# A change to a kernel

A Trainium2 kernel in raw Bass. Each change is traced through the code before it is run; then its result is given, and at the end why.

## The inputs

From the reference program:

~~~python
kernel_name = 'mk_lm_tower_d1_tok_ids768_r4_5d402c'
~~~

The reference program's inputs, by name, type and shape:

~~~text
x: int32 [2, 1024]
mask_BS_f1_0: float32 [2, 1024]
L0_tok_W3: float32 [64, 5, 3]
L0_tok_W5: float32 [64, 5, 5]
L0_tok_W7: float32 [64, 5, 7]
L0_tok_ln_gamma: float32 [192]
L0_tok_ln_beta: float32 [192]
L0_attn_qkv_w: float32 [2304, 192]
L0_attn_qkv_b: float32 [2304]
L0_attn_proj_w: float32 [192, 768]
L0_attn_proj_b: float32 [192]
L0_ffn_gumbel_weights: float32 [3]
L0_ffn_n1l_g: float32 [192]
L0_ffn_n1l_b: float32 [192]
L0_ffn_n1s_g: float32 [192]
L0_ffn_n1s_b: float32 [192]
L0_ffn_w_qkv: float32 [192, 576]
L0_ffn_w_proj: float32 [192, 192]
L0_ffn_b_proj: float32 [192]
L0_ffn_n2l_g: float32 [192]
L0_ffn_n2l_b: float32 [192]
L0_ffn_n2s_g: float32 [192]
L0_ffn_n2s_b: float32 [192]
L0_ffn_w_fc1: float32 [192, 768]
L0_ffn_b_fc1: float32 [768]
L0_ffn_w_fc2: float32 [768, 192]
L0_ffn_b_fc2: float32 [192]
~~~

## The kernel

This version passes the check below. Parts that the changes do not touch are left out, as marked.

~~~python
from contextlib import ExitStack
import concourse.bass as bass
from concourse import mybir
F32 = mybir.dt.float32
F32R = mybir.dt.float32r
BF16 = mybir.dt.bfloat16
I32 = mybir.dt.int32
ALU = mybir.AluOpType
ACT = mybir.ActivationFunctionType
AX = mybir.AxisListType
P = 128
B = 2
S = 1024
N = B * S
C = 192
CH = C - P
TB = N // P
KB = S // P
HALF = S // 2
H = 12
D1 = 64
D2 = 16
PAIRS = H // 2
MROW = 96
KC = MROW + 2
CONV_ROWS = 99
# ... lines 27 to 30 left out
NROT = 3
NP = 4
def tower(nc, a, out):
    with ExitStack() as ctx:
        def sb(name, shape, dt=F32):
            return ctx.enter_context(nc.sbuf_tensor(name, shape, dt))
        def sem(name):
            return ctx.enter_context(nc.semaphore(name))
        PS = ctx.enter_context(nc.psum_tensor("PS", [P, 8, HALF], F32))
# ... lines 40 to 42 left out
        HT = sb("HT", [P, TB, C])
        XAh = sb("XAh", [P, N], F32R)
        XAl = sb("XAl", [P, N], F32R)
        XC = sb("XC", [P, N], F32R)
        BIG = sb("BIG", [P, 12288])
        QK = sb("QK", [P, 8 * S], F32R)
        PA = sb("PA", [P, 6 * S])
        TQ = sb("TQ", [P, S])
        HH = sb("HH", [P, S], F32R)
        LL = sb("LL", [P, S], F32R)
        V1 = sb("V1", [P, B, KB, P])
        WRAW = sb("WRAW", [P, 2, 3, P])
        WH = sb("WH", [P, 2, 3, P], F32R)
        WL = sb("WL", [P, 2, 3, P], F32R)
        WP1 = sb("WP1", [P, 2, PAIRS, C])
        WP2 = sb("WP2", [MROW, B, 2, C])
        MZ = sb("MZ", [P, 2, KB, P], BF16)
        MC = sb("MC", [P, 2, KB])
        DEN = sb("DEN", [P, HALF])
        REC = sb("REC", [P, HALF])
        ORAW = sb("ORAW", [P, HALF])
# ... lines 64 to 73 stand in the diff
        qks = sb("qks", [P, 1])
        bvc = sb("bvc", [P, PAIRS])
        maskc = sb("maskc", [P, TB])
# ... lines 77 to 79 left out
        rows = sb("rows", [P, 5, C])
        bias1 = sb("bias1", [P, C])
        bias2 = sb("bias2", [P, B, C])
        biasM = sb("biasM", [P, B, C])
# ... lines 84 to 87 left out
        def q2_of(u):
            return QK[:, (4 + u % 2) * S:(5 + u % 2) * S]
        def k2_of(u):
            return QK[:, (6 + u % 2) * S:(7 + u % 2) * S]
# ... lines 92 to 95 left out
        def prob(i):
            return PA[:, (i % NP) * S:(i % NP + 1) * S]
        def psum_of(u):
# ... lines 99 to 105 stand in the diff
        HB = BIG[:, 3072:3072 + 3 * FB * HALF].rearrange("p (e m n) -> p e m n", e=3, m=FB)
        V2S = V1[:, 0, :, :].rearrange("p a b -> p (a b)")[:, 0:3 * KB * V2W].rearrange("p (u t d) -> p u t d", u=3, t=KB)
        O2U = [x[0:MROW, :].bitcast(F32).rearrange("p (g n) -> p g n", g=2) for x in (XAh, XAl)]
        R2 = [x.rearrange("p (b n) -> p b n", b=B) for x in (XC[0:MROW, :].bitcast(F32), BIG[0:MROW, 7168:9216])]
        O2 = BIG[0:MROW, 3072:3072 + 4 * S].rearrange("p (g b n) -> p g b n", g=2, b=B)
# ... lines 111 to 113 left out
        W2R = BIG[:, 9408:9408 + 6 * C]
        W2h = QK[:, 6 * S:6 * S + 6 * C]
        W2l = [QK[:, 6 * S + 6 * C:6 * S + 9 * C], WL[:, :, :, :].rearrange("p a b c -> p (a b c)")[:, 0:3 * C]]
# ... lines 117 to 123 stand in the diff
        RD = nc.dram_tensor("RD", [2, B, H // 2, S], F32, kind="Internal").ap()
        phase_done = sem("phase_done")
        loads = sem("loads")
        dve_step = sem("dve_step")
        act_step = sem("act_step")
        pool_step = sem("pool_step")
        consts = sem("consts")
# ... lines 131 to 136 stand in the diff
        xt_high = sem("xt_high")
        xt_t = sem("xt_t")
        xt_low = sem("xt_low")
# ... lines 140 to 144 left out
        rowmax = sem("rowmax")
# ... lines 146 to 148 left out
        rot_done = sem("rot_done")
        pv_done = sem("pv_done")
        psum_step = sem("psum_step")
        o_copied = sem("o_copied")
        rec_done = sem("rec_done")
        ot_done = sem("ot_done")
# ... lines 155 to 158 left out
        proj_ready = sem("proj_ready")
        proj_used = sem("proj_used")
# ... lines 161 to 179 left out
        def barrier(eng, name):
            nphase[name] = nphase.get(name, 0) + 1
# ... lines 182 to 187 stand in the diff
        def unit_tiles(j, var):
            t = []
# ... lines 190 to 207 left out
        START = [PRO, PRO + BODY0 - BODY, PRO + BODY0 + (PAIRS - 2) * BODY]
        tile_no = [{key_of(t): START[var] + n for n, t in enumerate(t for j in range(4) for t in unit_tiles(j, var))}
                   for var in (FIRST, MID, LAST)]
        R1 = START[LAST] + len(tile_no[LAST])
# ... lines 212 to 219 left out
        VBLK = [range(0, 3), range(3, 6), range(6, 8)]
# ... lines 221 to 224 left out
        def _(sp):
            for dst, src in [(PA[0:CONV_ROWS, 0:N].bitcast(I32), a["windows"]), (PA[0:CONV_ROWS, N:N + C], a["convw"]),
                             (vocab[:, :], a["vocab"]), (maskc[:, :], a["mask"]), (identF[:, :], a["ident"]),
                             (gcols[:, :, :, :, :].rearrange("p a b c d -> p (a b c d)"), a["gcols"]),
                             (qks[:, :], a["qks"]), (bvc[:, :], a["bvc"]), (b1c[:, :], a["b1c"]),
                             (WP1[:, :, :, :].rearrange("p a b c -> p (a b c)"), a["wp1"]),
                             (WP2[:, 0, :, :].rearrange("p b c -> p (b c)"), a["wp2"]),
# ... lines 232 to 239 stand in the diff
                sp.wait_ge(ll_done, nth)
                mb, mc = moved_b[k % 2], moved_c[k % 2]
                for dst, src, sem_ in [(q_of(k)[0:D1], HH[0:D1], mb), (q_of(k)[D1:P], LL[0:D1], mb),
                                       (k_of(k)[0:D1], HH[D1:P], mb), (k_of(k)[D1:P], HH[D1:P], mb),
                                       (q2_of(k)[0:D1], HH[0:D1], mc), (k2_of(k)[0:D1], LL[D1:P], mc)]:
                    sp.dma_start(dst.bitcast(F32), src.bitcast(F32)).then_inc(sem_, 16)
# ... lines 246 to 260 left out
                    move(j, nth)
            body1(0, FIRST)
# ... lines 263 to 272 stand in the diff
                for part in range(2):
                    sp.dma_start(k3_of(k)[2 * D2 * part:2 * D2 * part + 2 * D2].bitcast(F32),
                                 KD[b, h, D2 * part:D2 * part + D2].unsqueeze(0).broadcast_to([2, D2, S]))\
                        .then_inc(loaded3[k % 3], 16)
            for n, (m, b) in enumerate(M2):
                sp.wait_ge(q2_high, 2 * n + 2)
                sp.wait_ge(q2_low, 2 * n + 2)
                dst = (QD if m < 2 else KD)[b, 6 * (m % 2):6 * (m % 2) + 6]
                sp.dma_start(dst[:, 0:D2, :], HS[n % 2][0:MROW].bitcast(F32)).then_inc(q2_stored[n % 2], 16)
# ... lines 282 to 333 left out
            for i in range(2):
                sp.wait_ge(o2_stored[i], 64 * (H + 1))
            gather(1, 3, 6)
            sums(1)
            sp.dma_start(PA[:, 4 * FB * C:4 * FB * C + 2 * F], a["wfc1"]).then_inc(w_loaded, 16)
            sp.wait_ge(w_loaded, 32)
# ... lines 340 to 347 stand in the diff
            sp.wait_ge(stored, 16 * TB)
            barrier(sp, "sp")
        @block.gpsimd
        def _(pool):
            nc.gpsimd.memset(ones[:, :], 1.0).then_inc(consts, 1)
            nc.gpsimd.memset(MZ[:, :, :, :], 0.0).then_inc(consts, 1)
            pool.wait_ge(loads, 16 * 13)
            nc.gpsimd.tensor_scalar(WP2[:, 1, :, :], WP2[:, 0, :, :], gw[0:MROW, 0:1], None, ALU.mult).then_inc(pool_step, 1)
            nc.gpsimd.tensor_scalar(bias2[:, 1, :], rows[:, 3, :], gw[:, 0:1], None, ALU.mult).then_inc(pool_step, 1)
# ... lines 357 to 364 stand in the diff
                    u = 4 * p + j
                    for i in range(1, KB):
                        pool.wait_ge(rot_done, number(var, p, (j, "C", 1, i)) + 1)
                        if i == 1:
                            pool.wait_ge(rec_done, 4 * u + 4)
                            nc.gpsimd.tensor_tensor(psum_of(j), prob(0), prob(1), ALU.add).then_inc(psum_step, 1)
                        else:
                            pool.wait_ge(psum_step, NP + 7 * u + i - 1)
                            nc.gpsimd.tensor_tensor(psum_of(j), prob(i), psum_of(j), ALU.add).then_inc(psum_step, 1)
            body1(0, FIRST)
# ... lines 375 to 392 stand in the diff
                stage_v(u % 2, u // 2, u)
            def body2(it, last):
# ... lines 395 to 400 left out
            body2(H // 3 - 1, True)
            pool.wait_ge(w_loaded, 48)
            w = PA[:, 0:FB * C]
# ... lines 404 to 411 stand in the diff
            act.wait_ge(loads, 16 * 13)
            for t in range(TB):
# ... lines 414 to 439 stand in the diff
            def t_half(k, hh, hcol, n):
                take(n)
                nc.scalar.activation(TQ[:, HALF * hh:HALF * hh + HALF], rotT[k % NROT], ACT.Identity,
                                     scale=qks[:, 0:1], bias=qkbs[:, hcol:hcol + 1]).then_inc(rot_done, 1)
            def v_tile(k, b, part, n):
                take(n)
                blk = VBLK[part]
                nc.scalar.activation(V1[:, b, blk[0]:blk[-1] + 1, :].rearrange("p t d -> p (t d)"),
                                     rotT[k % NROT][:, 0:P * len(blk)], ACT.Copy).then_inc(rot_done, 1)
# ... lines 449 to 489 left out
            def copy_o(u):
                act.wait_ge(pv_done, NP + KB * (u + 1))
                act.wait_ge(ot_done, 2 * u + 2)
                nc.scalar.activation(ORAW[:, :], psO, ACT.Copy).then_inc(o_copied, 1)
            body1(0, FIRST)
            with act.Fori(1, PAIRS - 1) as p:
# ... lines 496 to 507 stand in the diff
                    if hh == 0 and n >= 2:
                        act.wait_ge(q2_stored[n % 2], 32 * (n // 2))
                    nc.scalar.activation(HS[n % 2][0:MROW, HALF * hh:HALF * hh + HALF], PS[0:MROW, (2 * n + hh) % 4, :],
                                         ACT.Identity, scale=0.25 if m < 2 else 1.0).then_inc(q2_high, 1)
# ... lines 512 to 521 left out
            def body2(it, last):
                for j in range(6):
                    u = 6 * it + j
                    k = ROT2 * j + PRO2
                    for i in range(KB):
                        if i == 7:
                            if not (last and j == 5):
                                for hh in range(2):
                                    act.wait_ge(rot_ready, base + it * 6 * ROT2 + k + 1)
                                    nc.scalar.activation(q3_of(j + 1)[MROW:MROW + 2, HALF * hh:HALF * hh + HALF],
                                                         rotT[k % NROT][MROW:MROW + 2, :], ACT.Copy).then_inc(rot_done, 1)
                                    k += 1
                        for hh in range(2):
                            act.wait_ge(rot_ready, base + it * 6 * ROT2 + k + 1)
                            if hh == 0:
                                act.wait_ge(pv_done, PV1 - NP + KB * u + i + 1)
                            nc.scalar.activation(prob(i)[:, HALF * hh:HALF * hh + HALF], rotT[k % NROT], ACT.Exp)\
                                .then_inc(rot_done, 1)
                            k += 1
# ... lines 541 to 550 stand in the diff
                    for m in range(FB):
                        act.wait_ge(fc1_ready, nh + 1)
# ... lines 553 to 559 left out
        def _(dve):
            cnt = [0]
            def link(ins):
                cnt[0] += 1
                ins.then_inc(dve_step, 1)
                dve.wait_ge(dve_step, cnt[0])
# ... lines 566 to 593 stand in the diff
            nc.vector.tensor_scalar(E, PA[0:CONV_ROWS, 0:N].bitcast(I32), vocab[0:CONV_ROWS, 0:1], None, ALU.is_equal)\
                .then_inc(conv_in, 1)
            link(nc.vector.tensor_copy(identB[:, :], identF[:, :]))
            dve.wait_ge(pool_step, 5)
            for i, heads, ch in ((1, HKEEP[1] * D2, KEEP[1]), (2, HKEEP[2] * D2, KEEP[2])):
                w = WP2[0:heads, 1, 0, 0:ch]
                note(nc.vector.scalar_tensor_tensor(out=w, in0=WP2[0:heads, 0, 0, 0:ch], scalar=gw[0:heads, i:i + 1], in1=w,
                                                    op0=ALU.mult, op1=ALU.add))
                for bias, r in ((bias2, 3), (biasM, 4)):
# ... lines 603 to 645 stand in the diff
                nc.vector.tensor_copy(WH[:, :, :, :], WRAW[:, :, :, :]).then_inc(wh_done, 1)
                dve.wait_ge(wh_done, 2 * p + 2)
                nc.vector.tensor_tensor(WL[:, :, :, :], WRAW[:, :, :, :], WH[:, :, :, :].bitcast(F32), ALU.subtract)\
                    .then_inc(wl_done, 1)
            def parts(u, n):
                dve.wait_ge(rot_done, n + 1)
                nc.vector.tensor_copy(HH[:, :], TQ[:, :]).then_inc(hh_done, 1)
# ... lines 653 to 723 left out
                body1(p, MID)
            body1(PAIRS - 1, LAST)
# ... lines 726 to 752 stand in the diff
                    if hh == 0 and n >= 2:
                        dve.wait_ge(q2_stored[n % 2], 32 * (n // 2))
                    s = slice(HALF * hh, HALF * hh + HALF)
                    nc.vector.scalar_tensor_tensor(out=LS[n % 2][0:MROW, s], in0=PS[0:MROW, (2 * n + hh) % 4, :],
                                                   scalar=0.25 if m < 2 else 1.0, in1=HS[n % 2][0:MROW, s].bitcast(F32),
                                                   op0=ALU.mult, op1=ALU.subtract).then_inc(q2_low, 1)
# ... lines 759 to 804 left out
            Zh, Zl = QK[0:MROW, 4 * F:5 * F], QK[0:MROW, 5 * F:6 * F]
            link(nc.vector.tensor_copy(Mh, raw))
# ... lines 807 to 831 stand in the diff
            barrier(dve, "dve")
        @block.tensor
# ... lines 834 to 858 stand in the diff
            def a_tile(k, b, hd, hh):
                for c, (x, w, r) in enumerate(CHUNKS):
                    mm = pe.matmul(rotT[k % NROT], w[:, r, hd, :], x[:, S * b + HALF * hh:S * b + HALF * hh + HALF],
                                   start=(c == 0), stop=(c == len(CHUNKS) - 1))
                mm.then_inc(rot_ready, 1)
            def v_tile(k, b, part):
                for x_, t in enumerate(VBLK[part]):
                    for c, (x, w, r) in enumerate(CHUNKS):
                        mm = pe.matmul(rotT[k % NROT][:, P * x_:P * x_ + P], x[:, S * b + P * t:S * b + P * t + P],
                                       w[:, r, 2, :], start=(c == 0), stop=(c == len(CHUNKS) - 1))
                mm.then_inc(rot_ready, 1)
            def m_tile(k, j, hh):
                for i in range(4):
                    mm = pe.matmul(rotT[k % NROT][:, P * i:P * i + P], MZ[:, j % 2, 4 * hh + i, :], identB[:, :],
                                   start=True, stop=True)
                mm.then_inc(rot_ready, 1)
            def b_tile(q, k_, i, n):
                pe.wait_ge(rowmax, n - 1)
                for hh in range(2):
                    mm = pe.matmul(scoreB[i % 2][:, hh, :], q[:, P * i:P * i + P], k_[:, HALF * hh:HALF * hh + HALF],
# ... lines 879 to 884 stand in the diff
                a_tile(n, 0, n // 2, n % 2)
            for part in range(3):
# ... lines 887 to 889 left out
            for i in range(KB):
                if i < 2:
                    for hh in range(2):
                        mm = pe.matmul(scoreB[i % 2][:, hh, :], q_of(0)[:, P * i:P * i + P],
# ... lines 894 to 903 left out
            def pv(j, i, u):
# ... lines 905 to 907 left out
                for lo in range(2):
                    half = lo if odd == 0 else 1 - lo
                    mm = pe.matmul(psO[D1 * lo:D1 * lo + D1, :], V1[:, b, i, D1 * odd:D1 * odd + D1],
# ... lines 911 to 964 left out
            def pv_wait(j, i, p, var):
                pe.wait_ge(rot_done, number(var, p, (j, "C", 1, i)) + 1)
# ... lines 967 to 970 left out
            pv_wait(3, KB - 1, PAIRS - 1, LAST)
            pv(3, KB - 1, 4 * PAIRS - 1)
# ... lines 973 to 994 stand in the diff
                m, b = M2[n // 2]
                if n >= 4:
                    pe.wait_ge(q2_low, n - 3)
                for c, (x, w, o) in enumerate(CH2):
                    mm = pe.matmul(PS[0:MROW, n % 4, :], w[:, o + MROW * m:o + MROW * m + MROW],
                                   x[:, S * b + HALF * (n % 2):S * b + HALF * (n % 2) + HALF], start=(c == 0), stop=(c == 4))
                mm.then_inc(q2_ready, 1)
            for t in range(TB):
                if t >= 4:
                    pe.wait_ge(q2_high, 16 + t - 3)
                for c, (x, w, o) in enumerate(CH2):
                    mm = pe.matmul(PS[:, 4 + t % 4, 0:C], x[:, P * t:P * t + P], w[:, o + 2 * C:o + 3 * C],
# ... lines 1007 to 1013 stand in the diff
                    pe.wait_ge(loaded3[n // KB], LOADS3)
                b_tile(q3_of(n // KB), k3_of(n // KB), n % KB, KB * UB + n)
            pe.wait_ge(mz_ready, UB + 2)
            pe.wait_ge(q2_high, 16 + TB)
            for hh in range(2):
                m_tile(hh, 0, hh)
            pe.wait_ge(rot_done, R1 + PRO2)
            def pv2(j, i, u):
# ... lines 1022 to 1024 left out
                for g in range(4):
                    mm = pe.matmul(psO[32 * g:32 * g + V2W, 0:256], V2S[:, j % 3, i, :], prob(i)[:, 256 * g:256 * g + 256],
                                   start=(i == 0), stop=(i == KB - 1))
                mm.then_inc(pv_done, 1)
            def body2(it, last):
                base = R1 + it * 6 * ROT2
                for j in range(6):
                    u = 6 * it + j
                    k = ROT2 * j + PRO2
                    for i in range(KB):
# ... lines 1035 to 1046 left out
                        for hh in range(2):
                            pe.wait_ge(rot_done, base + k - NROT + 1)
                            mm = pe.matmul(rotT[k % NROT], k3_of(j)[0:KC, P * i:P * i + P],
# ... lines 1050 to 1060 left out
                pe.wait_ge(rot_done, base + kk[1] + 1)
# ... lines 1062 to 1065 left out
            body2(H // 3 - 1, True)
            pe.wait_ge(rowmax, KB * 2 * UB)
            pe.wait_ge(o2_copied, 2 * H + 1)
# ... lines 1069 to 1087 stand in the diff
            HALFW = [(XAh[0:MROW], Mh[0:MROW], 0), (XAl[0:MROW], Mh[0:MROW], 0), (XAh[0:MROW], Ml[0:MROW], 0)]
            THIRD = [(XAh[0:MROW], Zh, 0), (XAl[0:MROW], Zh, 0), (XAh[0:MROW], Zl, 0)]
            pe.wait_ge(pool_step, 5 + 3)
            nh = 0
            for g in range(4):
                evals = [0] if g < 2 else [0, 1, 2]
                for e in evals:
                    chunks = (FULL, HALFW, THIRD)[e]
                    for m in range(FB):
                        if nh >= 4:
                            pe.wait_ge(fc1_used, nh - 3)
                        for c, (x, w, o) in enumerate(chunks):
                            mm = pe.matmul(PS[:, nh % 4, :], w[:, o + P * m:o + P * m + P], x[:, HALF * g:HALF * g + HALF],
# ... lines 1101 to 1129 left out
    for at in (0, 64):
# ... lines 1131 to 1148 left out
    for s_, n_ in ((1, "n1"), (2, "n2")):
# ... lines 1150 to 1185 left out
~~~

## The check

Each version is built for the chip and then run in the instruction-level simulator with its race detector on. The run must end, and the outputs must be finite and agree with the reference within bounds. A version can fail by a data race, a semaphore race, a deadlock, NaN or inf, wrong values, a read of memory that it has not written, or a refusal by the build. The simulator fills memory that was never written with NaN and refuses most reads of bytes that still belong to an earlier tile.

## Change 1, to the kernel above

~~~diff
--- before.py
+++ after.py
@@ -64,10 +64,11 @@
         identF = sb("identF", [P, P])
         identB = sb("identB", [P, P], BF16)
         ones = sb("ones", [P, D1])
-        STAT = sb("STAT", [P, TB, 6])
-        MV = sb("MV", [P, TB, 2])
-        SD = sb("SD", [P, TB])
-        RS = sb("RS", [P, TB])
+        STAT = sb("STAT", [P, 5, TB, 6])
+        MV = sb("MV", [P, 5, TB, 2])
+        SD = sb("SD", [P, 5, TB])
+        RS = sb("RS", [P, 5, TB])
+        NB = sb("NB", [P, 5, TB])
         gcols = sb("gcols", [P, 3, B, 2, 2])
         qkb = sb("qkb", [P, 2])
         qkbs = sb("qkbs", [P, 2])
@@ -99,7 +100,7 @@
             return PA[:, (NP + u % 2) * S:(NP + 1 + u % 2) * S]
         OT = BIG[:, :].rearrange("p (b h x n) -> p b h x n", b=B, h=PAIRS, x=2)
         Y = BIG[:, 0:TB * C].rearrange("p (t c) -> p t c", t=TB)
-        NT = BIG[:, TB * C:TB * C + TB * 2 * P].rearrange("p (t c) -> p t c", t=TB)
+        NT = [BIG[:, o:o + TB * 2 * P].rearrange("p (t c) -> p t c", t=TB) for o in (TB * C, TB * C, 7168)]
         V2W = D2 + 1
         V2 = BIG[:, 6144:6144 + B * KB * H * V2W].rearrange("p (b t h d) -> p b t h d", b=B, t=KB, h=H)
         O2S = [BIG[:, 9600 + 256 * i:9856 + 256 * i] for i in range(2)]
@@ -117,7 +118,11 @@
         HS = [HH[:, :], PA[:, 4 * S:5 * S].bitcast(F32R)]
         LS = [LL[:, :], PA[:, 5 * S:6 * S].bitcast(F32R)]
         M2 = [(m, b) for m in (0, 2, 1, 3) for b in range(B)]
-        XS = V1[:, :, :, :].rearrange("p b t d -> p (b t d)")
+        def xs(stage, g, c):
+            at = PA[:, 4 * S:6 * S] if stage == 0 else V1[:, :, :, :].rearrange("p b t d -> p (b t d)")
+            return at[:, (2 * (g % 2) + c) * HALF:(2 * (g % 2) + c + 1) * HALF]
+        def xbank(stage, g, c):
+            return PS[:, (4 if stage else 0) + 2 * (g % 2) + c, :]
         QD = nc.dram_tensor("QD", [B, H, 2 * D2, S], F32, kind="Internal").ap()
         KD = nc.dram_tensor("KD", [B, H, 2 * D2, S], F32, kind="Internal").ap()
         OD = nc.dram_tensor("OD", [B, H, V2W, S], F32, kind="Internal").ap()
@@ -131,6 +136,12 @@
         conv_in = sem("conv_in")
         conv_out = sem("conv_out")
         h0_ready = sem("h0_ready")
+        bias_ready = sem("bias_ready")
+        rs_ready = sem("rs_ready")
+        norm_done = sem("norm_done")
+        affine_done = sem("affine_done")
+        twice_done = sem("twice_done")
+        ht_ready = sem("ht_ready")
         var_ready = sem("var_ready")
         std_ready = sem("std_ready")
         tr_done = sem("tr_done")
@@ -182,6 +193,13 @@
             eng.drain().then_inc(phase_done, 1)
             eng.wait_ge(phase_done, 5 * nphase[name])
         block = ctx.enter_context(nc.Block())
+        LN = [(HT, HT, 1e-12), (HT, NT[0], 1e-5), (HT, Y, 1e-5), (Y, NT[1], 1e-5), (Y, NT[2], 1e-5)]
+        DOUBLE = [(0, 0), (0, 1), (1, 0), (0, 2), (1, 1), (0, 3), (1, 2), (1, 3)]
+        ITEMS = [[(j, g) for j, g in DOUBLE], [(2 + j, g) for j, g in DOUBLE], [(4, g) for g in range(4)]]
+        ITEM0 = [0, 8, 16]
+        TAKE = [{4: [0], 6: [1], 7: [2, 3]}, {4: [0], 6: [1], 7: [2, 3]}, {1: [0], 2: [1], 3: [2, 3]}]
+        def normed(stage, j, g):
+            return 4 * (ITEM0[stage] + ITEMS[stage].index((j, g)) + 1)
         BSLOT = [0, 0, 1, 2, 2, 2, 1, 0]
         PRO = 9
         FIRST, MID, LAST = range(3)
@@ -232,8 +250,6 @@
                              (gw[:, :], a["gw"].partition_broadcast(P)),
                              (rows[:, :, :], a["rows"].partition_broadcast(P))]:
                 sp.dma_start(dst, src).then_inc(loads, 16)
-            barrier(sp, "sp")
-            barrier(sp, "sp")
             sp.dma_start(WRAW[:, :, :, :].rearrange("p a b c -> p (a b c)"), a["w1"][0]).then_inc(raw1, 16)
             sp.dma_start(qkb[:, :], a["qkb"][0]).then_inc(raw1, 16)
             def move(k, nth):
@@ -263,10 +279,8 @@
             with sp.Fori(1, PAIRS - 1) as p:
                 body1(p, MID)
             body1(PAIRS - 1, LAST)
-            barrier(sp, "sp")
-            barrier(sp, "sp")
+            sp.wait_ge(norm_done, normed(1, 3, 3))
             sp.dma_start(W2R, a["w2qkv"]).then_inc(w_loaded, 16)
-            barrier(sp, "sp")
             def load3(b, h, k):
                 sp.dma_start(q3_of(k)[0:4 * D2].bitcast(F32), QD[b, h].unsqueeze(0).broadcast_to([2, 2 * D2, S]))\
                     .then_inc(loaded3[k % 3], 16)
@@ -340,8 +354,6 @@
             reciprocals_out(1)
             reciprocals_in(1)
             sp.dma_start(PA[:, 0:FB * C], a["wfc2"]).then_inc(w_loaded, 16)
-            barrier(sp, "sp")
-            barrier(sp, "sp")
             for t in range(TB):
                 sp.wait_ge(fc2_used, t + 1)
                 sp.dma_start(out[P * t:P * t + P, :], HT[:, t, :]).then_inc(stored, 16)
@@ -357,8 +369,35 @@
             nc.gpsimd.tensor_scalar(biasM[:, 1, :], rows[:, 4, :], gw[:, 0:1], None, ALU.mult).then_inc(pool_step, 1)
             nc.gpsimd.tensor_copy(bias2[:, 0, :], rows[:, 3, :]).then_inc(pool_step, 1)
             nc.gpsimd.tensor_copy(biasM[:, 0, :], rows[:, 4, :]).then_inc(pool_step, 1)
-            barrier(pool, "pool")
-            barrier(pool, "pool")
+            pool.wait_ge(pool_step, 5)
+            for i in range(2):
+                nc.gpsimd.memset(q2_of(i)[D1:P].bitcast(F32), 0.0).then_inc(consts, 1)
+                nc.gpsimd.memset(k2_of(i)[D1:P].bitcast(F32), 0.0).then_inc(consts, 1)
+            pool.wait_ge(consts, 6)
+            for i in range(2):
+                nc.gpsimd.memset(k2_of(i)[MROW:MROW + 2].bitcast(F32), 1.0).then_inc(consts, 1)
+            pool.wait_ge(consts, 8)
+            naff = [0]
+            def affine(g):
+                pool.wait_ge(norm_done, normed(0, 0, g))
+                blocks = HT[:, 4 * g:4 * g + 4, :]
+                for r, op in ((0, ALU.mult), (1, ALU.add)):
+                    naff[0] += 1
+                    nc.gpsimd.tensor_tensor(blocks, blocks, rows[:, r, :].unsqueeze(1).broadcast_to([P, 4, C]), op)\
+                        .then_inc(affine_done, 1)
+                    pool.wait_ge(affine_done, naff[0])
+            def twice(stage, j, g):
+                pool.wait_ge(norm_done, normed(stage, j, g))
+                blocks = NT[stage][:, 4 * g:4 * g + 4, :]
+                nc.gpsimd.tensor_copy(blocks[:, :, C:2 * P], blocks[:, :, P:C]).then_inc(twice_done, 1)
+            for j, g in ITEMS[0]:
+                if j == 0:
+                    affine(g)
+                else:
+                    twice(0, 1, g)
+            pool.wait_ge(bias_ready, 1)
+            nc.gpsimd.tensor_tensor(HT[:, :, :], HT[:, :, :], bias1[:, :].unsqueeze(1).broadcast_to([P, TB, C]), ALU.add)\
+                .then_inc(ht_ready, 1)
             pool.sem_inc(psum_step, NP)
             def body1(p, var):
                 for j in range(4):
@@ -375,18 +414,24 @@
             with pool.Fori(1, PAIRS - 1) as p:
                 body1(p, MID)
             body1(PAIRS - 1, LAST)
-            barrier(pool, "pool")
+            pool.wait_ge(norm_done, normed(1, 2, 0))
+            pool.wait_ge(psum_step, NP + 7 * 2 * H)
             for i in range(3):
                 nc.gpsimd.memset(q3_of(i)[D1:P].bitcast(F32), 0.0).then_inc(consts, 1)
                 nc.gpsimd.memset(k3_of(i)[D1:P].bitcast(F32), 0.0).then_inc(consts, 1)
-            pool.wait_ge(consts, 4 + 6)
+            pool.wait_ge(consts, 8 + 6)
             for i in range(3):
                 nc.gpsimd.memset(k3_of(i)[MROW:MROW + 2].bitcast(F32), 1.0).then_inc(consts, 1)
-            barrier(pool, "pool")
-            barrier(pool, "pool")
+            pool.wait_ge(consts, 8 + 9)
+            for g in range(4):
+                twice(1, 3, g)
+            pool.wait_ge(tr_done, 8)
             nc.gpsimd.memset(V2[:, :, :, :, D2:V2W], 1.0).then_inc(consts, 1)
             pool.wait_ge(q2_high, 16 + TB)
-            pool.wait_ge(consts, 4 + 9 + 1)
+            pool.wait_ge(consts, 8 + 9 + 1)
+            for b in range(B):
+                nc.gpsimd.tensor_tensor(HT[:, KB * b:KB * b + KB, :], HT[:, KB * b:KB * b + KB, :],
+                                        biasM[:, b, :].unsqueeze(1).broadcast_to([P, KB, C]), ALU.add).then_inc(ht_ready, 1)
             def stage_v(b, h, k):
                 nc.gpsimd.tensor_copy(V2S[:, k % 3, :, :], V2[:, b, :, h, :]).then_inc(v2s_ready, 1)
             for u in range(3):
@@ -404,8 +449,10 @@
             for i in range(3):
                 nc.gpsimd.tensor_scalar(PA[:, (i + 1) * FB * C:(i + 2) * FB * C], w, gw[:, i:i + 1], None, ALU.mult)\
                     .then_inc(pool_step, 1)
-            barrier(pool, "pool")
-            barrier(pool, "pool")
+            for g in range(4):
+                twice(2, 4, g)
+            pool.wait_ge(ht_ready, 3)
+            nc.gpsimd.tensor_tensor(HT[:, :, :], HT[:, :, :], Y[:, :, :], ALU.add).then_inc(ht_ready, 1)
             barrier(pool, "pool")
         @block.scalar
         def _(act):
@@ -414,26 +461,35 @@
                 act.wait_ge(conv_out, t // 2 * 2 + 2)
                 nc.scalar.activation(HT[:, t, :], PS[:, t // 2, 256 * (t % 2):256 * (t % 2) + C], ACT.Identity,
                                      scale=maskc[:, t:t + 1]).then_inc(h0_ready, 1)
-            nstd = [0]
-            def std():
-                nstd[0] += 1
-                act.wait_ge(var_ready, nstd[0])
-                nc.scalar.activation(SD[:, :], SD[:, :], ACT.Sqrt).then_inc(std_ready, 1)
-            std()
-            std()
-            barrier(act, "act")
             nx = [0]
-            def transposed(stage):
-                for g in range(4):
-                    nx[0] += 1
-                    act.wait_ge(tr_done, nx[0])
-                    cols = slice(HALF * g, HALF * g + HALF)
-                    for c, dst in ((0, XAh), (1, XC)):
-                        nc.scalar.activation(dst[:, cols], PS[:, 2 * (g % 2) + c, :], ACT.Identity,
-                                             scale=gcols[:, stage, g // 2, c, 0:1], bias=gcols[:, stage, g // 2, c, 1:2])\
-                            .then_inc(xt_high, 1)
-            transposed(0)
-            barrier(act, "act")
+            def x_parts(stage, g):
+                nx[0] += 1
+                act.wait_ge(tr_done, nx[0])
+                if g >= 2:
+                    act.wait_ge(xt_low, 2 * (nx[0] - 2))
+                cols = slice(HALF * g, HALF * g + HALF)
+                for c, dst in ((0, XAh), (1, XC)):
+                    for to, s_ in ((xs(stage, g, c), xt_t), (dst[:, cols], xt_high)):
+                        nc.scalar.activation(to, xbank(stage, g, c), ACT.Identity, scale=gcols[:, stage, g // 2, c, 0:1],
+                                             bias=gcols[:, stage, g // 2, c, 1:2]).then_inc(s_, 1)
+            def layer_norms(stage):
+                def deviation(k):
+                    j, g = ITEMS[stage][k]
+                    act.wait_ge(var_ready, ITEM0[stage] + k + 1)
+                    sd = SD[:, j, 4 * g:4 * g + 4]
+                    nc.scalar.activation(sd, sd, ACT.Sqrt).then_inc(std_ready, 1)
+                deviation(0)
+                for k, (j, g) in enumerate(ITEMS[stage]):
+                    if k + 1 < len(ITEMS[stage]):
+                        deviation(k + 1)
+                    act.wait_ge(rs_ready, ITEM0[stage] + k + 1)
+                    src, dst, _ = LN[j]
+                    for t in range(4 * g, 4 * g + 4):
+                        nc.scalar.activation(dst[:, t, 0:C], src[:, t, :], ACT.Identity, scale=RS[:, j, t:t + 1],
+                                             bias=NB[:, j, t:t + 1]).then_inc(norm_done, 1)
+                    for g_ in TAKE[stage].get(k, []):
+                        x_parts(stage, g_)
+            layer_norms(0)
             act.sem_inc(o_copied, 1)
             def take(n):
                 act.wait_ge(rot_ready, n + 1)
@@ -496,12 +552,7 @@
                 body1(p, MID)
             body1(PAIRS - 1, LAST)
             copy_o(4 * PAIRS - 1)
-            barrier(act, "act")
-            std()
-            std()
-            barrier(act, "act")
-            transposed(1)
-            barrier(act, "act")
+            layer_norms(1)
             for n, (m, b) in enumerate(M2):
                 for hh in range(2):
                     act.wait_ge(q2_ready, 2 * n + hh + 1)
@@ -541,10 +592,7 @@
             with act.Fori(0, H // 3 - 1) as it:
                 body2(it, False)
             body2(H // 3 - 1, True)
-            std()
-            barrier(act, "act")
-            transposed(2)
-            barrier(act, "act")
+            layer_norms(2)
             nh = 0
             for g in range(4):
                 for e in range(1 if g < 2 else 3):
@@ -566,28 +614,45 @@
             def note(ins):
                 cnt[0] += 1
                 ins.then_inc(dve_step, 1)
-            nln = [0]
-            def stats(src, eps):
-                for t in range(TB):
-                    note(nc.vector.bn_stats(STAT[:, t, :], src[:, t, :]))
-                dve.wait_ge(dve_step, cnt[0])
-                for t in range(TB):
-                    note(nc.vector.bn_aggr(MV[:, t, :], STAT[:, t, :]))
-                dve.wait_ge(dve_step, cnt[0])
-                nln[0] += 1
-                nc.vector.tensor_scalar(SD[:, :], MV[:, :, 1], eps, None, ALU.add).then_inc(var_ready, 1)
-                dve.wait_ge(std_ready, nln[0])
-                link(nc.vector.reciprocal(RS[:, :], SD[:, :]))
-            def twice():
-                link(nc.vector.tensor_copy(NT[:, :, C:2 * P], NT[:, :, P:C]))
-            def normalise(dst, src):
-                for t in range(TB):
-                    note(nc.vector.tensor_scalar(dst[:, t, 0:C], src[:, t, :], MV[:, t, 0:1], RS[:, t:t + 1],
-                                                 ALU.subtract, ALU.mult))
-                dve.wait_ge(dve_step, cnt[0])
+            nx = [0]
+            def x_low(stage, g):
+                nx[0] += 1
+                n = nx[0]
+                cols = slice(HALF * g, HALF * g + HALF)
+                dve.wait_ge(xt_high, 2 * n - 1)
+                nc.vector.tensor_tensor(XAl[:, cols], xs(stage, g, 0), XAh[:, cols].bitcast(F32), ALU.subtract)\
+                    .then_inc(xt_low, 1)
+                dve.wait_ge(xt_high, 2 * n)
+                nc.vector.tensor_tensor(XC[64:P, cols], xs(stage, g, 1)[64:P], XC[64:P, cols].bitcast(F32), ALU.subtract)\
+                    .then_inc(xt_low, 1)
+            def layer_norms(stage, before):
+                def stats(k):
+                    j, g = ITEMS[stage][k]
+                    before(j, g)
+                    src, _, eps = LN[j]
+                    blocks = range(4 * g, 4 * g + 4)
+                    for t in blocks:
+                        note(nc.vector.bn_stats(STAT[:, j, t, :], src[:, t, :]))
+                    dve.wait_ge(dve_step, cnt[0])
+                    for t in blocks:
+                        note(nc.vector.bn_aggr(MV[:, j, t, :], STAT[:, j, t, :]))
+                    dve.wait_ge(dve_step, cnt[0])
+                    nc.vector.tensor_scalar(SD[:, j, 4 * g:4 * g + 4], MV[:, j, 4 * g:4 * g + 4, 1], eps, None, ALU.add)\
+                        .then_inc(var_ready, 1)
+                stats(0)
+                for k, (j, g) in enumerate(ITEMS[stage]):
+                    if k + 1 < len(ITEMS[stage]):
+                        stats(k + 1)
+                    cols = slice(4 * g, 4 * g + 4)
+                    dve.wait_ge(std_ready, ITEM0[stage] + k + 1)
+                    link(nc.vector.reciprocal(RS[:, j, cols], SD[:, j, cols]))
+                    nc.vector.scalar_tensor_tensor(out=NB[:, j, cols], in0=MV[:, j, cols, 0], scalar=-1.0, in1=RS[:, j, cols],
+                                                   op0=ALU.mult, op1=ALU.mult).then_inc(rs_ready, 1)
+                    for g_ in TAKE[stage].get(k, []):
+                        x_low(stage, g_)
             dve.wait_ge(loads, 16 * 13)
             E = QK[0:CONV_ROWS, 0:N]
-            WS = WH[:, :, :, :].rearrange("p a b c -> p (a b c)")[0:CONV_ROWS, 0:C]
+            WS = HH[0:CONV_ROWS, 0:C]
             link(nc.vector.tensor_copy(WS, PA[0:CONV_ROWS, N:N + C]))
             link(nc.vector.tensor_tensor(WS[64:CONV_ROWS], PA[64:CONV_ROWS, N:N + C], WS[64:CONV_ROWS].bitcast(F32),
                                          ALU.subtract))
@@ -603,43 +668,14 @@
                     note(nc.vector.scalar_tensor_tensor(out=bias[:, 1, 0:ch], in0=rows[:, r, 0:ch], scalar=gw[:, i:i + 1],
                                                         in1=bias[:, 1, 0:ch], op0=ALU.mult, op1=ALU.add))
                 dve.wait_ge(dve_step, cnt[0])
-            dve.wait_ge(h0_ready, TB)
-            stats(HT, 1e-12)
-            normalise(HT, HT)
-            g3 = rows[:, 0, :].unsqueeze(1).broadcast_to([P, TB, C])
-            b3 = rows[:, 1, :].unsqueeze(1).broadcast_to([P, TB, C])
-            link(nc.vector.tensor_tensor(HT[:, :, :], HT[:, :, :], g3, ALU.mult))
-            link(nc.vector.tensor_tensor(HT[:, :, :], HT[:, :, :], b3, ALU.add))
-            stats(HT, 1e-5)
-            normalise(NT, HT)
-            twice()
-            barrier(dve, "dve")
-            nx = [0]
-            def transposed(stage):
-                for g in range(4):
-                    nx[0] += 1
-                    n = nx[0]
-                    cols = slice(HALF * g, HALF * g + HALF)
-                    t = [XS[:, (2 * (g % 2) + c) * HALF:(2 * (g % 2) + c + 1) * HALF] for c in range(2)]
-                    if g >= 2:
-                        dve.wait_ge(xt_low, 2 * (n - 2))
-                    for c in range(2):
-                        dve.wait_ge(xt_high, 2 * (n - 1) + c + 1)
-                        nc.vector.tensor_scalar(t[c], PS[:, 2 * (g % 2) + c, :], gcols[:, stage, g // 2, c, 0:1],
-                                                gcols[:, stage, g // 2, c, 1:2], ALU.mult, ALU.add).then_inc(xt_t, 1)
-                    dve.wait_ge(xt_t, 2 * n)
-                    nc.vector.tensor_tensor(XAl[:, cols], t[0], XAh[:, cols].bitcast(F32), ALU.subtract).then_inc(xt_low, 1)
-                    nc.vector.tensor_tensor(XC[64:P, cols], t[1][64:P], XC[64:P, cols].bitcast(F32), ALU.subtract)\
-                        .then_inc(xt_low, 1)
-                dve.wait_ge(xt_low, 2 * nx[0])
-            transposed(0)
-            for i in range(2):
-                note(nc.vector.memset(q2_of(i)[D1:P].bitcast(F32), 0.0))
-                note(nc.vector.memset(k2_of(i)[D1:P].bitcast(F32), 0.0))
-            dve.wait_ge(dve_step, cnt[0])
-            for i in range(2):
-                nc.vector.memset(k2_of(i)[MROW:MROW + 2].bitcast(F32), 1.0).then_inc(consts, 1)
-            barrier(dve, "dve")
+            dve.wait_ge(proj_ready, 1)
+            nc.vector.tensor_tensor(bias1[:, :], PS[:, 7, 0:C], rows[:, 2, :], ALU.add).then_inc(bias_ready, 1)
+            def before0(j, g):
+                if j == 0:
+                    dve.wait_ge(h0_ready, 4 * g + 4)
+                else:
+                    dve.wait_ge(affine_done, 2 * g + 2)
+            layer_norms(0, before0)
             def split_w(p):
                 dve.wait_ge(raw1, 32 * p + 32)
                 nc.vector.tensor_scalar(qkbs[:, :], qkb[:, :], qks[:, 0:1], None, ALU.mult).then_inc(wh_done, 1)
@@ -726,27 +762,25 @@
             for q in range(4):
                 recip(4 * PAIRS - 1, q, number(LAST, PAIRS - 1, (3, "D", 0, 0)))
             outputs(4 * PAIRS - 1, 3, PAIRS - 1)
-            barrier(dve, "dve")
-            dve.wait_ge(proj_ready, 1)
-            link(nc.vector.tensor_tensor(bias1[:, :], PS[:, 7, 0:C], rows[:, 2, :], ALU.add))
-            for t in range(TB):
-                link(nc.vector.tensor_tensor(HT[:, t, :], HT[:, t, :], bias1[:, :], ALU.add))
-                dve.wait_ge(proj_ready, t + 2)
-                nc.vector.tensor_tensor(HT[:, t, :], PS[:, t % 7, 0:C], HT[:, t, :], ALU.add).then_inc(proj_used, 1)
-            dve.wait_ge(proj_used, TB)
-            stats(HT, 1e-5)
-            normalise(Y, HT)
-            stats(Y, 1e-5)
-            normalise(NT, Y)
-            twice()
-            barrier(dve, "dve")
+            def before1(j, g):
+                if j == 2:
+                    for t in range(4 * g, 4 * g + 4):
+                        dve.wait_ge(proj_ready, t + 2)
+                        note_used(nc.vector.tensor_tensor(HT[:, t, :], PS[:, t % 4, 0:C], HT[:, t, :], ALU.add))
+                    dve.wait_ge(proj_used, used[0])
+                else:
+                    dve.wait_ge(norm_done, normed(1, 2, g))
+            used = [0]
+            def note_used(ins):
+                used[0] += 1
+                ins.then_inc(proj_used, 1)
+            dve.wait_ge(ht_ready, 1)
+            layer_norms(1, before1)
             dve.wait_ge(w_loaded, 16)
             link(nc.vector.tensor_copy(W2h, W2R))
             for i in range(2):
                 s = slice(3 * C * i, 3 * C * i + 3 * C)
                 nc.vector.tensor_tensor(W2l[i], W2R[:, s], W2h[:, s].bitcast(F32), ALU.subtract).then_inc(wl_done, 1)
-            transposed(1)
-            barrier(dve, "dve")
             for n, (m, b) in enumerate(M2):
                 for hh in range(2):
                     dve.wait_ge(q2_high, 2 * n + hh + 1)
@@ -807,25 +841,17 @@
             link(nc.vector.tensor_tensor(Ml, raw, Mh.bitcast(F32), ALU.subtract))
             scale_outputs(1)
             dve.wait_ge(dve_step, cnt[0])
-            for t in range(TB):
-                dve.wait_ge(proj_ready, TB + 1 + t + 1)
-                nc.vector.tensor_tensor(Y[:, t, :], PS[:, t % 8, 0:C], Y[:, t, :], ALU.add).then_inc(proj_used, 1)
             note(nc.vector.memset(Zh[64:MROW].bitcast(F32), 0.0))
             note(nc.vector.memset(Zl[64:MROW].bitcast(F32), 0.0))
             note(nc.vector.tensor_copy(Zh[0:64], Mh[0:64, 0:F].bitcast(F32)))
             note(nc.vector.tensor_copy(Zl[0:64], Ml[0:64, 0:F].bitcast(F32)))
-            dve.wait_ge(proj_used, 2 * TB)
-            stats(Y, 1e-5)
-            normalise(NT, Y)
-            twice()
-            link(nc.vector.tensor_tensor(HT[:, :, :], HT[:, :, :], Y[:, :, :], ALU.add))
-            for b in range(B):
-                note(nc.vector.tensor_tensor(HT[:, KB * b:KB * b + KB, :], HT[:, KB * b:KB * b + KB, :],
-                                             biasM[:, b, :].unsqueeze(1).broadcast_to([P, KB, C]), ALU.add))
-            dve.wait_ge(dve_step, cnt[0])
-            barrier(dve, "dve")
-            transposed(2)
-            barrier(dve, "dve")
+            def before2(j, g):
+                for t in range(4 * g, 4 * g + 4):
+                    dve.wait_ge(proj_ready, TB + 1 + t + 1)
+                    note_used(nc.vector.tensor_tensor(Y[:, t, :], PS[:, t % 4, 0:C], Y[:, t, :], ALU.add))
+                dve.wait_ge(proj_used, used[0])
+            layer_norms(2, before2)
+            dve.wait_ge(ht_ready, 4)
             for t in range(TB):
                 dve.wait_ge(fc2_ready, t + 1)
                 nc.vector.tensor_tensor(HT[:, t, :], PS[:, 4 + t % 4, 0:C], HT[:, t, :], ALU.add).then_inc(fc2_used, 1)
@@ -834,25 +860,29 @@
         def _(pe):
             pe.wait_ge(conv_in, 1)
             pe.wait_ge(dve_step, 2)
-            WS = WH[:, :, :, :].rearrange("p a b c -> p (a b c)")[0:CONV_ROWS, 0:C]
+            WS = HH[0:CONV_ROWS, 0:C]
             for t in range(TB):
                 pe.matmul(PS[:, t // 2, 256 * (t % 2):256 * (t % 2) + C], QK[0:CONV_ROWS, P * t:P * t + P], WS,
                           start=True, stop=True).then_inc(conv_out, 1)
-            barrier(pe, "pe")
+            pe.wait_ge(h0_ready, TB)
+            for p in range(PAIRS):
+                mm = pe.matmul(PS[:, 7, 0:C], bvc[:, p:p + 1].broadcast_to([P, P]), WP1[:, 0, p, :],
+                               start=(p == 0), stop=(p == PAIRS - 1))
+            mm.then_inc(proj_ready, 1)
             nx = [0]
-            def transposed():
-                n0 = nx[0]
-                for g in range(4):
-                    if g >= 2:
-                        pe.wait_ge(xt_t, 2 * (n0 + g - 1))
-                    for tb in range(4):
-                        pe.transpose(PS[:, 2 * (g % 2), P * tb:P * tb + P], NT[:, 4 * g + tb, 0:P], identF[:, :])
-                        c2 = NT[:, 4 * g + tb, P:2 * P]
-                        mm = pe.transpose(PS[:, 2 * (g % 2) + 1, P * tb:P * tb + P], c2, identF[:, :])
-                    mm.then_inc(tr_done, 1)
-                nx[0] += 4
-            transposed()
-            barrier(pe, "pe")
+            def transpose(stage, g):
+                nx[0] += 1
+                pe.wait_ge(twice_done, nx[0])
+                if g >= 2:
+                    pe.wait_ge(xt_high, 2 * (nx[0] - 2))
+                for tb in range(4):
+                    cols = slice(P * tb, P * tb + P)
+                    pe.transpose(xbank(stage, g, 0)[:, cols], NT[stage][:, 4 * g + tb, 0:P], identF[:, :])
+                    mm = pe.transpose(xbank(stage, g, 1)[:, cols], NT[stage][:, 4 * g + tb, P:2 * P], identF[:, :])
+                mm.then_inc(tr_done, 1)
+            for g in range(4):
+                transpose(0, g)
+            pe.wait_ge(xt_low, 8)
             def free(n):
                 pe.wait_ge(rot_done, n - NROT + 1)
             CHUNKS = [(XAh, WH, 0), (XAl, WH, 0), (XAh, WL, 0), (XC, WH, 1), (XC, WL, 1)]
@@ -879,6 +909,7 @@
                                    start=True, stop=True)
                 mm.then_inc(b_ready, 1)
             pe.wait_ge(wl_done, 1)
+            pe.wait_ge(bias_ready, 1)
             for n in range(4):
                 if n == 3:
                     free(n)
@@ -973,22 +1004,22 @@
             k = tile_no[LAST][(3, "D", 0, 0)]
             free(k)
             den(k, 3, 4 * PAIRS - 1)
-            barrier(pe, "pe")
-            for p in range(PAIRS):
-                mm = pe.matmul(PS[:, 7, 0:C], bvc[:, p:p + 1].broadcast_to([P, P]), WP1[:, 0, p, :],
-                               start=(p == 0), stop=(p == PAIRS - 1))
-            mm.then_inc(proj_ready, 1)
+            pe.wait_ge(rowmax, KB * 2 * H)
             for t in range(TB):
                 b, half, blk = t // KB, t % KB // 4, t % 4
-                if t >= 7:
-                    pe.wait_ge(proj_used, t - 6)
+                if t % KB == 0:
+                    pe.wait_ge(ot_done, 2 + 2 * (2 * H - 2 + 2 * b))
+                if t >= 4:
+                    pe.wait_ge(proj_used, t - 3)
                 for p in range(PAIRS):
-                    mm = pe.matmul(PS[:, t % 7, 0:C], OT[:, b, p, half, P * blk:P * blk + P], WP1[:, half, p, :],
+                    mm = pe.matmul(PS[:, t % 4, 0:C], OT[:, b, p, half, P * blk:P * blk + P], WP1[:, half, p, :],
                                    start=(p == 0), stop=(p == PAIRS - 1))
                 mm.then_inc(proj_ready, 1)
-            barrier(pe, "pe")
-            transposed()
-            barrier(pe, "pe")
+            pe.wait_ge(rot_done, R1)
+            pe.wait_ge(o_copied, 1 + 2 * H)
+            for g in range(4):
+                transpose(1, g)
+            pe.wait_ge(xt_low, 16)
             CH2 = [(XAh, W2h, 0), (XAl, W2h, 0), (XAh, W2l[0], 0), (XC, W2h, 3 * C), (XC, W2l[1], 0)]
             pe.wait_ge(wl_done, PAIRS + 2)
             for n in range(16):
@@ -1007,7 +1038,7 @@
                                    start=(c == 0), stop=(c == 4))
                 mm.then_inc(q2_ready, 1)
             UB = 2 * H
-            pe.wait_ge(consts, 4 + 9 + 1)
+            pe.wait_ge(consts, 8 + 9 + 1)
             pe.wait_ge(q2_low, 16)
             for n in range(AHEAD):
                 if n % KB == 0:
@@ -1069,19 +1100,19 @@
             pe.wait_ge(ot_done, 2 + 2 * UB + 2)
             def proj2(t, g):
                 b, blk = t // KB, t % KB
-                return pe.matmul(PS[:, t % 8, 0:C], O2[:, g, b, P * blk:P * blk + P], WP2[:, b, g, :],
+                return pe.matmul(PS[:, t % 4, 0:C], O2[:, g, b, P * blk:P * blk + P], WP2[:, b, g, :],
                                  start=(g == 0), stop=(g == 1))
-            for t in range(8):
+            for t in range(4):
                 proj2(t, 0)
             pe.wait_ge(ot_done, 2 + 2 * UB + 4)
             for t in range(TB):
-                if t >= 8:
-                    pe.wait_ge(proj_used, TB + t - 7)
+                if t >= 4:
+                    pe.wait_ge(proj_used, TB + t - 3)
                     proj2(t, 0)
                 proj2(t, 1).then_inc(proj_ready, 1)
-            barrier(pe, "pe")
-            transposed()
-            barrier(pe, "pe")
+            for g in range(4):
+                transpose(2, g)
+            pe.wait_ge(xt_low, 24)
             Mh, Ml = QK[:, 0:2 * F], QK[:, 2 * F:4 * F]
             Zh, Zl = QK[0:MROW, 4 * F:5 * F], QK[0:MROW, 5 * F:6 * F]
             FULL = [(XAh, Mh, 0), (XAl, Mh, 0), (XAh, Ml, 0), (XC, Mh, F), (XC, Ml, F)]
~~~

### Trace

1. The diff, in order.
 - STAT, MV, SD and RS gain a layer-norm axis of 5; NB is new.
 - NT becomes three views of BIG. XS becomes `xs`, and `xbank` picks PSUM banks.
 - Six semaphores and the LN/ITEMS/TAKE tables are added.
 - SP, Pool, ACT, DVE and PE lose every inner barrier. Pool takes the affine, the doubling, the q2/k2 memsets and the HT adds. ACT takes normalisation and both transposed copies.
 - WS moves from WH to HH; bias1 is formed early.
 - Both projections use banks `t % 4`; transposes 1 and 2 use banks 4..7.
 - `consts` targets rise by 4.

2. Space. Bytes per partition: HT 12288, XAh/XAl/XC 24576, BIG 49152, QK 32768, PA 24576, TQ/HH/LL 12288, V1 8192, WRAW/WH/WL 9216, WP1 9216, WP2 3072, MZ 4096, MC 64, DEN/REC/ORAW 6144, identities and ones 1024, rows and biases 7680, statistics 3520. The sum is 207872, and the small printed columns add about 200. Lines 77 to 79 are left out, but the names visible there (vocab, gw, b1c) are short columns. The Trainium skill's SBUF page leaves about 208 KiB, 212992 bytes. It fits by over 4 KiB.

3. Does stage 0 lock up? Items are (0,0),(0,1),(1,0),(0,2),(1,1),(0,3),(1,2),(1,3). DVE runs stats(0) and stats(1), then gives rs_ready 1. ACT has var_ready 2 for `deviation(1)`, normalises item 0, and norm_done is 4. Pool affine(0) waits for 4 and gives affine_done 2, which stats(2) awaits. Middle: stats(4) needs affine_done 4, thus norm_done 8, from ACT item 1 with rs_ready 2 and var_ready 3, both given. Last: stats(7) needs affine_done 8, thus norm_done 24, from item 5 with rs_ready 6. Pool's order before affine(3) needs only norm_done 20. ACT's x_parts(0,0) after item 4 needs twice_done 1, thus norm_done 12. No cycle.

4. Could transpose buffers be reused too soon? For g=2 PE waits xt_high 2, after all four ACT reads of banks 0 and 1. ACT waits xt_low 2 before rewriting the xs slots. DVE waits xt_high 1 and reads an xs slot written by the ACT instruction before it; the tensor page calls ACT strict FIFO, and the PSUM page says engine-attached updates fire on completion. The xs slots are PA 4096..6143, while windows and convw end at 2240. Clean.

5. Early bias1 uses bank 7. PE waits `h0_ready, TB`, so ACT has read conv tiles 14 and 15. DVE waits proj_ready 1 and gives bias_ready; PE awaits that before phase 1. Pool's HT add awaits bias_ready, and its last twice has awaited norm_done 32, behind all stage 0 HT readers. bvc and WP1 were loaded before conv_in, because DVE waited for all 13 loads.

6. The removed barrier also covered MZ, ones, identB and the q2/k2 fill. Pool now waits consts 6, then 8, before any affine. Every PE transpose, and all later ACT and DVE work, descends from those affines. The fill touches QK slots 4..7; E is in slots 0 and 1. DVE's linked identB copy precedes stats. WS in HH is read by the conv matmuls, far ahead of `parts`.

7. Does stage 1 overwrite OT while PE reads it? OT b=0 is BIG 0..6143, b=1 is 6144..12287. ACT's first Y write needs rs_ready 9, after stats(1), which waited proj_ready 9: tiles 0..7, all of b=0, are complete. Y ends at 3071; NT[1] groups 0..2 span 3072..6143. Group 3, at 6144..7167, follows stats(5), which waited proj_ready 17, every tile. W2R at 9408 waits norm_done 64. V2's memset waits tr_done 8. All overlaps close.

8. Projection waits. t=0 waits ot_done 46 and t=8 waits 50. copy_o(u) waits 2u+2, so 22 finished units give 46 and 24 give 50. This needs j 0,1 to be batch 0; that mapping is left out. Banks 0..3 wait rowmax 192, matching b_tile's count for 24 units. Banks 4..7 wait rot_done R1 and o_copied 25, which is the one sem_inc plus 24 copies. PE and DVE: t=15 needs proj_used 12, from stats(3). ACT's x_parts(1,0) at k=4 therefore cannot trap PE, and stats(7) gets norm_done 56 afterwards.

9. Pool's q3/k3 memsets follow norm_done 36, behind projection tile 7 and so behind phase 1's PE reads. consts run 8, 14, 17, 18; PE waits 18. `twice(1,3,g)` gives 5..8 and the transposes ask the same. xs in V1 is read before xt_low 16; V2S staging comes after q2_high 32, which descends from it.

10. Stage 2. proj2 t=4 waits proj_used 17, t=15 waits 28. Transposes start after t=15. DVE's x_low(2,0) comes at k=1, after stats(2) has added tiles 0..11, which is exactly 28. ACT deviation(2) has var_ready 19. No deadlock, with no slack either. NT[2] at 7168..11263 misses O2 (3072..7167), still being read; R2[1] was consumed by scale_outputs(1) before DVE entered the norms.

11. HT at the end. Pool adds biasM after q2_high 32 (ht_ready 2, 3), then Y after norm_done 80 (4). DVE waits 4. Y is final, and its stats readers precede those norms. Zh and Zl notes are covered by stats(0)'s dve_step wait, then xt_low 24. NB = -mean*RS reproduces (x-mean)*RS. The old removals balance: sp, pool and dve lose 7 barriers each, act and pe 7.

12. Weighing: the riskiest new access is ACT writing Y over OT, closed by stats(1) waiting proj_ready 9 before rs_ready 9. The tightest dependency is stage 2's 28. What remains is the hidden unit order and hidden waits. The forecast is a pass.

Verdict before the run: it passes the check (chance of passing: 84 in 100).

### Result

The version passed the check.

## Why change 1 passed

A near version failed with a data race:

~~~text
RaceCondition: Single-core race (core 0)
WRITE(BIG) without proper synchronization with prior op READ(BIG) which is PE instruction #4591, but this WRITE is only synchronized with PE instructions through #4590.
Prior Instruction I-9581 :  PE Matmult wait:S[proj_used]>=25 out=[dt.float32@PS_set:[[4096, 128], [1, 192]]] in=[dt.float32@WP2_set+384:[[768, 96], [1, 192]], dt.float32@BIG_set+4608:[[12288, 96], [1, 128]]] start_tensor_calc=True stop_tensor_calc=False tile_size=(128, 128) tile_position=(0, 0) 
[cut]
~~~

From that version to this one:

~~~diff
--- before.py
+++ after.py
@@ -101,5 +101,5 @@
         OT = BIG[:, :].rearrange("p (b h x n) -> p b h x n", b=B, h=PAIRS, x=2)
         Y = BIG[:, 0:TB * C].rearrange("p (t c) -> p t c", t=TB)
-        NT = BIG[:, TB * C:TB * C + TB * 2 * P].rearrange("p (t c) -> p t c", t=TB)
+        NT = [BIG[:, o:o + TB * 2 * P].rearrange("p (t c) -> p t c", t=TB) for o in (TB * C, TB * C, 7168)]
         V2W = D2 + 1
         V2 = BIG[:, 6144:6144 + B * KB * H * V2W].rearrange("p (b t h d) -> p b t h d", b=B, t=KB, h=H)
@@ -194,5 +194,5 @@
             eng.wait_ge(phase_done, 5 * nphase[name])
         block = ctx.enter_context(nc.Block())
-        LN = [(HT, HT, 1e-12), (HT, NT, 1e-5), (HT, Y, 1e-5), (Y, NT, 1e-5), (Y, NT, 1e-5)]
+        LN = [(HT, HT, 1e-12), (HT, NT[0], 1e-5), (HT, Y, 1e-5), (Y, NT[1], 1e-5), (Y, NT[2], 1e-5)]
         DOUBLE = [(0, 0), (0, 1), (1, 0), (0, 2), (1, 1), (0, 3), (1, 2), (1, 3)]
         ITEMS = [[(j, g) for j, g in DOUBLE], [(2 + j, g) for j, g in DOUBLE], [(4, g) for g in range(4)]]
@@ -389,5 +389,6 @@
             def twice(stage, j, g):
                 pool.wait_ge(norm_done, normed(stage, j, g))
-                nc.gpsimd.tensor_copy(NT[:, 4 * g:4 * g + 4, C:2 * P], NT[:, 4 * g:4 * g + 4, P:C]).then_inc(twice_done, 1)
+                blocks = NT[stage][:, 4 * g:4 * g + 4, :]
+                nc.gpsimd.tensor_copy(blocks[:, :, C:2 * P], blocks[:, :, P:C]).then_inc(twice_done, 1)
             for j, g in ITEMS[0]:
                 if j == 0:
@@ -877,6 +878,6 @@
                 for tb in range(4):
                     cols = slice(P * tb, P * tb + P)
-                    pe.transpose(xbank(stage, g, 0)[:, cols], NT[:, 4 * g + tb, 0:P], identF[:, :])
-                    mm = pe.transpose(xbank(stage, g, 1)[:, cols], NT[:, 4 * g + tb, P:2 * P], identF[:, :])
+                    pe.transpose(xbank(stage, g, 0)[:, cols], NT[stage][:, 4 * g + tb, 0:P], identF[:, :])
+                    mm = pe.transpose(xbank(stage, g, 1)[:, cols], NT[stage][:, 4 * g + tb, P:2 * P], identF[:, :])
                 mm.then_inc(tr_done, 1)
             for g in range(4):
~~~

The easiest place to break is stage 2, where normalised blocks go into `BIG` while PE still reads `O2` (3072 to 7167) for the second projection. The printed wait `proj_used >= 25` is `TB + t - 3` at t=12. The operand offset 4608 equals 3072 + 1024 + 4*128, so the reader is `proj2(12, 0)`.

In the near version the single `NT` began at 3072. Block t=6 began at 3072 + 6*256 = 4608. Its normalisation is item 1, whose `rs_ready` follows `stats(2)`. That call waited only for tiles 0 to 11, which fits a write synchronised through #4590 and not #4591. The writer is likely ACT's normalisation of block 6, because the message is cut before naming it.

`for o in (TB * C, TB * C, 7168)`, with `(Y, NT[2], 1e-5)`, moves this output to 7168 to 11263, past the end of `O2`. Pool and PE follow through `NT[stage]`. Stage 1 may keep 3072: blocks 0 to 11 stay inside OT's b=0 half, whose readers finished at `proj_ready` 9, and group 3 follows `proj_ready` 17. The deciding rule comes from the message: a write must be ordered behind every earlier read of the same bytes.

The trace in hindsight. The forecast was right. Step 10 decided it: "NT[2] at 7168..11263 misses O2 (3072..7167), still being read" is exactly the separation that the near version lacked. Step 12 instead ranked Y over OT as the riskiest access; that overlap is real and step 7 closes it. 

Left-out lines carried part of step 2 (the small columns), step 8 (unit order and `ot_done` counts) and step 10 (the body of `scale_outputs`). The pass settles those doubts for the check: the build found space, the run ended, and no race was reported. It settles nothing about a chip.

To carry over. When barriers between phases are replaced by per-group semaphores, compare each group's write range in a shared buffer with the reads that its own semaphore chain has really covered, separately for each stage that reuses the view.
